# A change to a kernel

A Trainium2 kernel in raw Bass. Each change is traced through the code before it is run; then its result is given, and at the end why.

## The inputs

From the reference program:

~~~python
kernel_name = 'mk_seq_preln_d1_jaxref_r4_6bef95'
~~~

The reference program's inputs, by name, type and shape:

~~~text
L0_attn_x: float32 [16, 512, 256]
L0_attn_Wq: float32 [256, 256]
L0_attn_bq: float32 [256]
L0_attn_Wk: float32 [256, 256]
L0_attn_bk: float32 [256]
L0_attn_Wv: float32 [256, 256]
L0_attn_bv: float32 [256]
L0_attn_Wo: float32 [256, 256]
L0_attn_bo: float32 [256]
L0_attn_J_attn: float32 [16, 16, 16]
L0_attn_lambda_attn: float32 []
L0_ffn_ln_scale: float32 [256]
L0_ffn_ln_bias: float32 [256]
L0_ffn_gate_w: float32 [8, 256]
L0_ffn_Wg: float32 [8, 256, 512]
L0_ffn_Wu: float32 [8, 256, 512]
L0_ffn_Wd: float32 [8, 512, 256]
L0_ffn_sWg: float32 [256, 512]
L0_ffn_sWu: float32 [256, 512]
L0_ffn_sWd: float32 [512, 256]
~~~

## The kernel

This version passes the check below. Parts that the changes do not touch are left out, as marked.

~~~python
import concourse.bass as bass
from concourse import mybir
from contextlib import ExitStack
F32 = mybir.dt.float32
F32R = mybir.dt.float32r
BF16 = mybir.dt.bfloat16
I32 = mybir.dt.int32
ALU = mybir.AluOpType
ACT = mybir.ActivationFunctionType
AX = mybir.AxisListType
P = 128
NB, S, D = 16, 512, 256
H, HD = 16, 16
KT = D // P
TT = S // P
NT = NB * TT
HG = 4
G = H // HG
PG = P // HD
NE, INTER = 8, 512
IT = INTER // P
EPS = 1e-5
MASK = -1e30
LOWEST = -3e38
NSLOT = 2 * NT + NE - 1
ZR = 3
EARLY = 4
LEAD = 8
STEPS = G * TT
STRIP = 2 * HD
# ... lines 31 to 37 stand in the diff
        self.i, self.off, self.pace = i, off, pace
        self.v = off if isinstance(i, int) and i == 0 else i * pace + off
        self.par = off % 2
        self.quad = off % 4
        self.fixed = isinstance(i, int)
    def plus(self, k):
        return Batch(self.i, self.off + k, self.pace)
    def half(self):
        return self.off // 2 if self.fixed else self.i * (self.pace // 2) + self.off // 2
    def at_least(self, n):
        return (not self.fixed) or self.off >= n
    def at_most(self, n):
        return (not self.fixed) or self.off <= n
def over_batches(eng, batch):
# ... lines 52 to 77 left out
    for at, (step, pl, kind, j, rel) in enumerate(PIECES):
# ... lines 79 to 85 left out
        for _, _, kind, j, rel in reversed(PIECES[:upto]):
# ... lines 87 to 89 left out
def build(nc, x, wqT, bq, wkT, bk, wvT, bv, woT, bo, J, lam, lns, lnb, gwT, Wg, Wu, Wd, sWg, sWu, sWd, out):
# ... lines 91 to 94 left out
    x1_d = nc.dram_tensor("x1_d", [NB, P, TT, D], F32, kind="Internal").ap()
    ys_d = nc.dram_tensor("ys_d", [NT, P, D], F32, kind="Internal").ap()
    xs_d = nc.dram_tensor("xs_d", [NSLOT * P, XW], F32, kind="Internal").ap()
    y2_d = nc.dram_tensor("y2_d", [(NSLOT + 2 * NT) * P, D], F32, kind="Internal").ap()
    top = ExitStack()
    with top:
        def sbt(ctx, name, shape, dt=F32):
            return ctx.enter_context(nc.sbuf_tensor(name, shape, dt))
        ident = sbt(top, "ident", [P, P])
        mv2 = sbt(top, "mv2", [P, NT, 2])
        eps = sbt(top, "eps", [P, 1])
        rstd2 = sbt(top, "rstd2", [P, NT])
        slot_e = sbt(top, "slot_e", [1, NSLOT], I32)
        shared = [sbt(top, name, [P, 2, KT * INTER], F32R) for name in ("swg", "swu", "swd")]
        kept = sbt(top, "kept", [P, 2, KT, S], F32R)
        xs_zeroed = top.enter_context(nc.semaphore("xs_zeroed"))
        with ExitStack() as mid:
            ones = sbt(mid, "ones", [P, P])
            gws = sbt(mid, "gws", [P, KT, NE])
            gwb = sbt(mid, "gwb", [P, KT, NE])
            lgT = sbt(mid, "lgT", [P, NB, P])
            with ExitStack() as c:
                attention_stage(nc, c, sbt, x_v, wqT, bq, wkT, bk, wvT, bv, woT, bo, J, lam,
                                rec_d, x1_d, xs_d, ident, ones, mv2, eps, xs_zeroed,
                                lns, lnb, gwT, gws, gwb, lgT, Wg, Wu, Wd, whi_d, wlo_d, (sWg, sWu, sWd), shared)
            pos = sbt(mid, "pos", [P, NT, 2], I32)
# ... lines 121 to 129 stand in the diff
            combine_stage(nc, c, sbt, shared, kept, x1_d, y2_d, ys_d, out, ident, mv2, rstd2)
def attention_stage(nc, ctx, sbt, x_v, wqT, bq, wkT, bk, wvT, bv, woT, bo, J, lam,
                    rec_d, x1_d, xs_d, ident, ones, mv2, eps, xs_zeroed,
                    lns, lnb, gwT, gws, gwb, lgT, Wg, Wu, Wd, whi_d, wlo_d, shared_weights, shared):
    def sb(name, shape, dt=F32):
        return sbt(ctx, name, shape, dt)
    def sem(name):
        return ctx.enter_context(nc.semaphore(name))
    wq = sb("wq", [P, KT, D])
    wk = sb("wk", [P, KT, D])
    wv = sb("wv", [P, KT, D])
    wo = sb("wo", [P, KT, D])
    bq_c = sb("bq_c", [P, 2])
# ... lines 143 to 158 left out
    with nc.cleanup_on_exit(), ExitStack() as c1:
# ... lines 160 to 163 left out
        s_w = nc.alloc_semaphore("s_w")
        s_j = nc.alloc_semaphore("s_j")
        s_x = [nc.alloc_semaphore(f"s_x{r}") for r in range(EARLY)]
        s_kz = nc.alloc_semaphore("s_kz")
        s_jz = nc.alloc_semaphore("s_jz")
        s_id0 = nc.alloc_semaphore("s_id0")
        s_id = nc.alloc_semaphore("s_id")
        s_st = nc.alloc_semaphore("s_st")
        s_ag = nc.alloc_semaphore("s_ag")
        s_ep = nc.alloc_semaphore("s_ep")
        s_sq = nc.alloc_semaphore("s_sq")
        s_r0 = nc.alloc_semaphore("s_r0")
        block = c1.enter_context(nc.Block())
        @block.sync
        def _(sp):
            sp.dma_start(xs1[:, 0], x_v[0]).then_inc(s_x[0], 16)
            sp.wait_ge(s_jz, 1)
            for h in range(H):
                r = (h % PG) * HD
                sp.dma_start(jb[r:r + HD, h // PG, r:r + HD], J[h]).then_inc(s_j, 16)
            for r in range(1, EARLY):
                sp.dma_start(xs1[:, r], x_v[r]).then_inc(s_x[r], 16)
            sp.wait_ge(s_w, 16 * 16)
            sp.wait_ge(s_j, 16 * H)
        @block.scalar
        def _(act):
# ... lines 190 to 194 left out
            act.dma_start(lam_b[:], lam.rearrange("(o n) -> o n", o=1).to_broadcast([P, 1])).then_inc(s_w, 16)
            act.wait_ge(s_ep, 1)
            act.wait_ge(s_ag, TT)
            nc.scalar.activation(rstd1[:, 0:TT], mv1[:, 0:TT, 1], ACT.Sqrt, bias=eps[:, 0:1]).then_inc(s_sq, 1)
# ... lines 199 to 209 left out
        def _(pool):
# ... lines 211 to 235 left out
        def _(dve):
# ... lines 237 to 280 left out
    ps_rows = [ctx.enter_context(nc.psum_tensor(f"ps_rows{r}", [P, S], F32)) for r in range(3)]
    ps_cols = [ctx.enter_context(nc.psum_tensor(f"ps_cols{r}", [P, S], F32)) for r in range(3)]
    ps_o = ctx.enter_context(nc.psum_tensor("ps_o", [P, S], F32))
    ps_m = ctx.enter_context(nc.psum_tensor("ps_m", [P, S], F32))
# ... lines 285 to 341 left out
    block = ctx.enter_context(nc.Block())
    @block.tensor
    def _(pe):
# ... lines 345 to 633 left out
        dve.nop(nofuse=True).then_inc(xn_ready, 1)
# ... lines 635 to 678 left out
    def _(sp):
# ... lines 680 to 793 left out
class SharedExpert:
    def __init__(self, nc, ctx, sbt, tag, base, count, turned, weights, kept, x1_d, ys_d, ident, mv2, rstd2):
        def sb(name, shape, dt=F32):
            return sbt(ctx, name + tag, shape, dt)
        def sem(name):
            return ctx.enter_context(nc.semaphore(name + tag))
        self.nc, self.base, self.count, self.weights = nc, base, count, weights
        self.x1_d, self.ys_d, self.ident, self.mv2, self.rstd2 = x1_d, ys_d, ident, mv2, rstd2
# ... lines 802 to 806 left out
        self.turned = turned
# ... lines 808 to 813 left out
        self.ps_t = [ctx.enter_context(nc.psum_tensor(f"ps_t{r}" + tag, [P, S], F32)) for r in range(2)]
        self.ps_g = [ctx.enter_context(nc.psum_tensor(f"ps_g{r}" + tag, [P, S], F32)) for r in range(2)]
        self.ps_u = [ctx.enter_context(nc.psum_tensor(f"ps_u{r}" + tag, [P, S], F32)) for r in range(2)]
        self.ps_y = [ctx.enter_context(nc.psum_tensor(f"ps_y{r}" + tag, [P, 2, D], F32)) for r in range(2)]
# ... lines 818 to 831 left out
        self.y_stored = [sem(f"y_stored{r}") for r in range(2)]
        self.a_store = 32 if base == 0 else 16
    def has(self, s):
        return s.at_least(0) and s.at_most(self.count - 1)
# ... lines 836 to 841 left out
    def load(self, eng, s):
        if not self.has(s):
            return
        if s.at_least(2):
            eng.wait_ge(self.y_taken, (s.v - 1) * 2)
            eng.nop(nofuse=True)
        eng.dma_start(self.x1[:, s.par], self.batch_of(self.x1_d, s)).then_inc(self.x1_loaded[s.par], 16)
    def load_in(self, eng, s):
        if not self.turns(s):
            return
        if s.at_least(self.turned[0] + 1):
            eng.wait_ge(self.x2_ready, s.v - self.turned[0])
            eng.nop(nofuse=True)
        eng.dma_start(self.xin[:], self.batch_of(self.x1_d, s)).then_inc(self.xin_loaded, 16)
    def store(self, eng, s):
        if not self.has(s):
            return
        ys_v = self.ys_d.rearrange("(c t) p d -> c p t d", t=TT)
        for j in range(2):
            eng.wait_ge(self.y_taken, s.v * 2 + j + 1)
            eng.nop(nofuse=True)
            eng.dma_start(self.batch_of(ys_v, s)[:, 2 * j:2 * j + 2], self.ysb[:, s.par, j]).then_inc(self.y_stored[s.par], 16)
    def transposes(self, pe, s):
        if not self.turns(s):
            return
        nc = self.nc
        n = s.v - self.turned[0]
        pe.wait_ge(self.x2_ready, n + 1)
        for k in range(KT):
            if n:
                pe.wait_ge(self.xt_lo, (n - 1) * KT + k + 1)
            for t in range(TT):
                mm = nc.tensor.transpose(self.ps_t[k][:, t * P:(t + 1) * P], self.x2[:, s.par, t, k * P:(k + 1) * P], self.ident[:])
            mm.then_inc(self.xt_ready, 1)
    def gate_up(self, pe, s, i):
        nc = self.nc
        if i == 0 and s.v >= self.turned[0]:
            pe.wait_ge(self.xt_lo, (s.v - self.turned[0] + 1) * KT)
        for w, bank, freed, done in ((self.wg, self.ps_g, self.sg_ready, self.g_ready),
                                     (self.wu, self.ps_u, self.h_ready, self.u_ready)):
            if i >= 2 or s.at_least(1):
                pe.wait_ge(freed, s.v * IT + i - 1)
            for at, (wp, xp) in enumerate(PART_PAIRS):
                for k in range(KT):
                    mm = nc.tensor.matmul(bank[i % 2][:], w[:, wp, k, i * P:(i + 1) * P], self.x2T[self.slot_of(s)][:, xp, k],
                                          start=at == 0 and k == 0, stop=at == 2 and k == KT - 1)
            mm.then_inc(done, 1)
    def down(self, pe, s):
        nc = self.nc
        pe.wait_ge(self.h_lo, s.v * IT + IT)
        for j in range(2):
            if s.at_least(1):
                pe.wait_ge(self.y_taken, s.v * 2 + j - 1)
            for tt in range(2):
                t = 2 * j + tt
                for at, (hp, wp) in enumerate(PART_PAIRS):
                    for i in range(IT):
# ... lines 899 to 908 stand in the diff
        if self.has(s):
            self.gate_up(pe, s, 2)
            self.gate_up(pe, s, 3)
    def copies(self, act, s):
        if not self.turns(s):
            return
        for k in range(KT):
            act.wait_ge(self.xt_ready, (s.v - self.turned[0]) * KT + k + 1)
            if s.at_least(2):
                act.wait_ge(self.u_ready, (s.v - 1) * IT)
            self.nc.scalar.activation(self.x2T[self.slot_of(s)][:, 0, k], self.ps_t[k][:], ACT.Copy).then_inc(self.xt_hi, 1)
    def scalar_round(self, act, s, beside):
        if not self.has(s):
            return
        for i in range(IT):
            act.wait_ge(self.g_ready, s.v * IT + i + 1)
            if i >= 2 or s.at_least(1):
                act.wait_ge(self.h_ready, s.v * IT + i - 1)
            self.nc.scalar.activation(self.sg[:, i % 2], self.ps_g[i % 2][:], ACT.Silu).then_inc(self.sg_ready, 1)
            if i:
                self.upper(act, s, i - 1)
            if i == 1:
                self.copies(act, s.plus(1))
            if i < IT - 1:
                beside(s, i)
        self.upper(act, s, IT - 1)
        beside(s, IT - 1)
    def upper(self, act, s, i):
        act.wait_ge(self.h_ready, s.v * IT + i + 1)
        if s.at_least(2):
            act.wait_ge(self.y_ready, (s.v - 1) * 2)
        self.nc.scalar.activation(self.hT[:, s.par, 0, i], self.h[:, i % 2], ACT.Copy).then_inc(self.h_hi, 1)
    def norm(self, dve, s):
        if not self.turns(s):
            return
        n = s.v - self.turned[0]
        dve.wait_ge(self.xin_loaded, (n + 1) * 16)
        if n >= 2:
            dve.wait_ge(self.xt_ready, (n - 1) * KT)
        for t in range(TT):
            at = (s.v + self.base) * TT + t
            if s.fixed:
                m, rs = self.mv2[:, at, 0:1], self.rstd2[:, at:at + 1]
            else:
                m, rs = self.mv2[:, bass.ds(at, 1), 0], self.rstd2[:, bass.ds(at, 1)]
            a = self.nc.vector.tensor_scalar(self.x2[:, s.par, t], self.xin[:, t], m, rs, ALU.subtract, ALU.mult)
        a.then_inc(self.x2_ready, 1)
    def product(self, dve, s, i):
        dve.wait_ge(self.u_ready, s.v * IT + i + 1)
        dve.wait_ge(self.sg_ready, s.v * IT + i + 1)
        if i >= 2 or s.at_least(1):
            dve.wait_ge(self.h_lo, s.v * IT + i - 1)
        self.nc.vector.tensor_tensor(self.h[:, i % 2], self.sg[:, i % 2], self.ps_u[i % 2][:], ALU.mult)\
            .then_inc(self.h_ready, 1)
    def lower(self, dve, s, i):
        dve.wait_ge(self.h_hi, s.v * IT + i + 1)
        self.nc.vector.tensor_tensor(self.hT[:, s.par, 1, i], self.h[:, i % 2], self.hT[:, s.par, 0, i].bitcast(F32), ALU.subtract)\
            .then_inc(self.h_lo, 1)
    def lower_rows(self, dve, s):
        if not self.turns(s):
            return
        slot = self.slot_of(s)
        for k in range(KT):
            dve.wait_ge(self.xt_hi, (s.v - self.turned[0]) * KT + k + 1)
            self.nc.vector.tensor_tensor(self.x2T[slot][:, 1, k], self.ps_t[k][:], self.x2T[slot][:, 0, k].bitcast(F32),
                                         ALU.subtract).then_inc(self.xt_lo, 1)
    def outputs(self, dve, s):
        dve.wait_ge(self.x1_loaded[s.par], (s.half() + 1) * 16)
        for j in range(2):
            dve.wait_ge(self.y_ready, s.v * 2 + j + 1)
            if s.at_least(2) and j == 0:
                dve.wait_ge(self.y_stored[s.par], s.half() * self.a_store)
            self.nc.vector.tensor_tensor(self.ysb[:, s.par, j], self.ps_y[j][:], self.x1[:, s.par, 2 * j:2 * j + 2], ALU.add)\
                .then_inc(self.y_taken, 1)
    def vector_unit(self, dve, s, i):
        if i == 2 and self.has(s.plus(-1)):
            self.outputs(dve, s.plus(-1))
        if self.has(s):
            self.product(dve, s, i)
        if i and self.has(s):
            self.lower(dve, s, i - 1)
        if i == 1 and self.has(s):
# ... lines 991 to 1001 stand in the diff
    sgb = sb("sgb", [P, 2, NE])
    a = sb("ra", [P, NT, NE])
    b = sb("rb", [P, NT, NE])
    prob = sb("prob", [P, NT, NE])
    oh = [sb(f"oh{r}", [P, NT, NE]) for r in range(2)]
    rank = sb("rank", [P, NT, NE])
    m1 = sb("m1", [P, NT])
    m2 = sb("m2", [P, NT])
    cc = sb("cc", [P, NT])
    desc = sb("desc", [P, NE])
    one64 = sb("one64", [P, NT])
    tot = sb("tot", [P, NE])
    toti = sb("toti", [P, NE], I32)
    incl = sb("incl", [P, NE])
    base = sb("base", [P, NE])
    start = sb("start", [1, NSLOT])
# ... lines 1018 to 1027 stand in the diff
    sums_ready = sem("sums_ready")
# ... lines 1029 to 1065 stand in the diff
        nc.gpsimd.iota(desc[:], pattern=[[-1, NE]], base=NE, channel_multiplier=0,
                       allow_small_or_imprecise_dtypes=True).then_inc(iotas, 1)
        nc.gpsimd.iota(place[:, :, :, 0].rearrange("p (b t) r -> p b t r", t=TT), pattern=[[S, NB], [1, TT], [NT * P, 2]], base=NSLOT * P,
# ... lines 1069 to 1081 stand in the diff
            return ap.unsqueeze(1).to_broadcast([P, NT, NE])
        def tt(o, x, y, op):
# ... lines 1084 to 1240 stand in the diff
    def sem(name):
        return ctx.enter_context(nc.semaphore(name))
    GU = KT * INTER
    w_hi = sb("w_hi", [P, NE, 3, GU], F32R)
    w_lo = sb("w_lo", [P, NE, 3, GU], BF16)
    xr = sb("xr", [P, 2, XW])
    to = sb("to", [P, 4, 1], I32)
    spare = sb("spare", [P, NSLOT])
    share = sb("share", [P, 4, 1])
    x_hi = sb("x_hi", [P, 2, KT, P], F32R)
    x_lo = sb("x_lo", [P, 2, KT, P], F32R)
    x_bf = sb("x_bf", [P, 2, KT, P], BF16)
    sg = sb("sg_e", [P, 2, INTER])
    h = sb("h_e", [P, 2, INTER])
    h_hi = sb("h_hi", [P, 2, IT, P], F32R)
# ... lines 1256 to 1258 left out
    ps_x = ctx.enter_context(nc.psum_tensor("ps_x", [P, KT, P], F32))
    ps_g = ctx.enter_context(nc.psum_tensor("ps_ge", [P, INTER], F32))
    ps_u = ctx.enter_context(nc.psum_tensor("ps_ue", [P, INTER], F32))
    ps_h = ctx.enter_context(nc.psum_tensor("ps_h", [P, IT, P], F32))
    ps_y = [ctx.enter_context(nc.psum_tensor(f"ps_ye{r}", [P, D], F32)) for r in range(2)]
# ... lines 1264 to 1283 left out
    y_stored = [sem(f"ye_stored{r}") for r in range(2)]
    block = ctx.enter_context(nc.Block())
# ... lines 1286 to 1299 left out
    def _(sp):
        for e in range(NE):
            sp.dma_start(w_hi[:, e].bitcast(F32), whi_d[e].rearrange("p m k n -> p m (k n)")).then_inc(w_loaded, 16)
            sp.dma_start(w_lo[:, e], wlo_d[e].rearrange("p m k n -> p m (k n)")).then_inc(w_loaded, 16)
            sp.wait_ge(w_loaded, (e + 1) * 32)
            sp.nop(nofuse=True).then_inc(w_ready, 1)
    @block.gpsimd
    def _(pool):
# ... lines 1308 to 1311 left out
        def step(s):
            if exists(s) and s.at_most(NSLOT - 3):
                pool.wait_ge(tx_ready, s.v + 1)
                pool.nop(nofuse=True)
                pool.wait_ge(to_ready, s.v + 1)
                pool.nop(nofuse=True)
                pool.wait_ge(share_ready, s.v + 1)
                pool.nop(nofuse=True)
                pool.dma_start(xr[:, s.par], rows_of(xs_v, s.plus(2))).then_inc(x_loaded[s.par], 16)
            if exists(s.plus(-2)):
                d = s.plus(-2)
                pool.wait_ge(y_taken, d.v + 1)
                pool.nop(nofuse=True)
                nc.gpsimd.indirect_dma_start(y2_d[:, :], bass.IndirectOffsetOnAxis(ap=to[:, d.quad], axis=0), y[:, d.par], None)\
                    .then_inc(y_stored[d.par], 16)
# ... lines 1327 to 1330 left out
    def _(pe):
# ... lines 1332 to 1334 left out
        def product(bank, n, hi, lo, bf, m, e, ready, count):
            width = GU // n
            w = [t[:, bass.ds(e, 1), m].rearrange("p o n -> p (o n)") for t in (w_hi, w_lo)]
            for at, (part, side) in enumerate(((hi, 0), (bf, 1), (lo, 0))):
                if ready:
                    pe.wait_ge(ready[at], count)
                for k in range(n):
                    mm = nc.tensor.matmul(bank, part[:, k], w[side][:, k * width:(k + 1) * width],
                                          start=at == 0 and k == 0, stop=at == 2 and k == n - 1)
            return mm
        def turn_rows(s):
# ... lines 1346 to 1349 left out
            for k in range(KT):
                mm = nc.tensor.transpose(ps_x[:, k], xr[:, s.par, k * P:(k + 1) * P], ident[:])
# ... lines 1352 to 1362 left out
        def turn_hidden(s):
# ... lines 1364 to 1367 left out
            for k in range(IT):
                mm = nc.tensor.transpose(ps_h[:, k], h[:, s.par, k * P:(k + 1) * P], ident[:])
# ... lines 1370 to 1375 left out
        def step(s):
            if exists(s):
                e = expert(s)
                gate(s, e)
            if exists(s.plus(-2)):
                e_down = expert(s.plus(-2))
            if exists(s.plus(-1)):
                turn_hidden(s.plus(-1))
            if exists(s.plus(-2)):
                down(s.plus(-2), e_down)
            if s.at_most(NSLOT - 2):
                turn_rows(s.plus(1))
            if exists(s):
                up(s, e)
# ... lines 1390 to 1392 left out
    def _(act):
        def take_rows(s):
# ... lines 1395 to 1397 left out
            nc.scalar.activation(x_hi[:, s.par], ps_x[:], ACT.Copy).then_inc(xh_ready, 1)
            act.wait_ge(xh_ready, s.v + 1)
            nc.scalar.activation(x_bf[:, s.par], x_hi[:, s.par].bitcast(F32), ACT.Copy).then_inc(xb_ready, 1)
        def step(s):
            if exists(s):
# ... lines 1403 to 1405 left out
                nc.scalar.activation(sg[:, s.par], ps_g[:], ACT.Silu).then_inc(sg_ready, 1)
            if exists(s.plus(-1)):
# ... lines 1408 to 1411 left out
                nc.scalar.activation(h_hi[:, d.par], ps_h[:], ACT.Copy).then_inc(hh_ready, 1)
                act.wait_ge(hh_ready, d.v + 1)
                nc.scalar.activation(h_bf[:, d.par], h_hi[:, d.par].bitcast(F32), ACT.Copy).then_inc(hb_ready, 1)
# ... lines 1415 to 1419 left out
    def _(dve):
# ... lines 1421 to 1425 left out
        def step(s):
# ... lines 1427 to 1432 left out
            if exists(s.plus(-2)):
                d = s.plus(-2)
                dve.wait_ge(y_ready, d.v + 1)
                if d.at_least(2):
                    dve.wait_ge(y_stored[d.par], d.half() * 16)
                dve.wait_ge(share_ready, d.v + 1)
                dve.nop(nofuse=True)
                nc.vector.tensor_scalar(y[:, d.par], ps_y[d.par][:], share[:, d.quad], None, ALU.mult).then_inc(y_taken, 1)
            if s.at_most(NSLOT - 2):
                take_rows(s.plus(1))
            if exists(s):
# ... lines 1444 to 1447 left out
                nc.vector.tensor_tensor(h[:, s.par], sg[:, s.par], ps_u[:], ALU.mult).then_inc(h_ready, 1)
            if s.at_most(NSLOT - 2):
                destination(s.plus(1))
        def destination(s):
            if s.at_least(4):
                dve.wait_ge(y_stored[s.par], s.half() * 16 - 16)
            own = spare[:, s.off:s.off + 1] if s.fixed else spare[:, bass.ds(s.v, 1)]
            nc.vector.tensor_copy(share[:, s.quad], xr[:, s.par, D + 1:D + 2]).then_inc(share_ready, 1)
            nc.vector.tensor_tensor(to[:, s.quad], xr[:, s.par, D:D + 1], own, ALU.max).then_inc(to_ready, 1)
        dve.wait_ge(spare_ready, 1)
        take_rows(Batch(0, 0))
        destination(Batch(0, 0))
        over_slots(dve, step)
def combine_stage(nc, ctx, sbt, shared, kept, x1_d, y2_d, ys_d, out, ident, mv2, rstd2):
# ... lines 1462 to 1468 stand in the diff
    loaded = [sem(f"loaded{r}") for r in range(RING)]
    stored = [sem(f"stored{r}") for r in range(RING)]
    own_loaded = [sem(f"own_loaded{r}") for r in range(2)]
    final_done = sem("final_done")
    own_done = sem("own_done")
    se = SharedExpert(nc, ctx, sbt, "_2", BASE, OWN, (1, OWN - 1), shared, kept, x1_d, ys_d, ident, mv2, rstd2)
    block = ctx.enter_context(nc.Block())
    ys_v = ys_d.rearrange("(b t) p d -> b p t d", t=TT)
    y2_v = y2_d[NSLOT * P:, :].rearrange("(r b p t) d -> b p r t d", r=2, b=NB, p=P)
    out_v = out.rearrange("b (t p) d -> b p t d", p=P)
    @block.sync
    def _(sp):
        def load_rows(b):
            r = b % RING
            if b >= RING:
                sp.wait_ge(final_done, (b - RING + 1) * 2)
            sp.dma_start(yr[:, r], y2_v[b]).then_inc(loaded[r], 16)
# ... lines 1486 to 1494 stand in the diff
            sp.dma_start(yo[:, o % 2], y2_v[BASE + o]).then_inc(own_loaded[o % 2], 16)
        def store_own(o):
            sp.wait_ge(own_done, (o + 1) * 2)
            sp.dma_start(out_v[BASE + o], se.ysb[:, o % 2].rearrange("p j t d -> p (j t) d")).then_inc(se.y_stored[o % 2], 16)
        se.load_in(sp, Batch(0, 1))
        se.load(sp, Batch(0, 0))
# ... lines 1501 to 1525 stand in the diff
            sp.wait_ge(se.y_stored[r], (OWN + 1 - r) // 2 * 16)
    @block.gpsimd
    def _(pool):
        for b in range(BASE):
            r = b % RING
            pool.wait_ge(loaded[r], (b // RING + 1) * 32)
# ... lines 1532 to 1537 stand in the diff
            se.tensor_round(pe, Batch(0, s))
    @block.scalar
    def _(act):
        for s in range(OWN + 1):
            se.scalar_round(act, Batch(0, s), lambda s, i: None)
    @block.vector
    def _(dve):
        def own_final(o):
            dve.wait_ge(own_loaded[o % 2], (o // 2 + 1) * 16)
            dve.wait_ge(se.y_taken, o * 2 + 2)
            y = se.ysb[:, o % 2].rearrange("p j t d -> p (j t) d")
            nc.vector.tensor_tensor(y, y, yo[:, o % 2, 0], ALU.add).then_inc(own_done, 1)
            dve.wait_ge(own_done, o * 2 + 1)
            nc.vector.tensor_tensor(y, y, yo[:, o % 2, 1], ALU.add).then_inc(own_done, 1)
        se.norm(dve, Batch(0, 1))
# ... lines 1553 to 1559 left out
def kernel(**inputs):
# ... lines 1561 to 1567 left out
    turned = {"L0_attn_Wq", "L0_attn_Wk", "L0_attn_Wv", "L0_attn_Wo", "L0_ffn_gate_w"}
# ... lines 1569 to 1583 left out
~~~

## The check

Each version is built for the chip and then run in the instruction-level simulator with its race detector on. The run must end, and the outputs must be finite and agree with the reference within bounds. A version can fail by a data race, a semaphore race, a deadlock, NaN or inf, wrong values, a read of memory that it has not written, or a refusal by the build. The simulator fills memory that was never written with NaN and refuses most reads of bytes that still belong to an earlier tile. The race detector takes semaphore waits and drains, with what follows from them, as order. Queue order serves between TensorE's matmuls and transposes, except in the row-tile case below; on another engine it does not order a compute instruction's write after an earlier compute instruction's read, whatever the distance. It also counts as data races, when nothing orders them, two engines on one PSUM bank and 32-partition quadrant, reads included; two matmuls from different row tiles of one tiling mode into one bank and quadrant; and two Pool instructions in which different Q7 cores both read or both write the same 16 partitions, the cores being counted from each operand's start partition. A wait on an engine's compute instruction covers its earlier compute instructions. Most reads of SBUF or PSUM bytes last written under another tensor's name are refused, padding included.

## Change 1, to the kernel above

~~~diff
--- before.py
+++ after.py
@@ -31,7 +31,7 @@
 STATISTIC_STEPS = (0, 2, 4, 6, 8, 10)
 SPLIT_STEPS = (3, 5, 8, 9, 11, 12)
 PROLOGUE, TAIL = -1, NB
-SHARED_FIRST = 11
+SHARED_FIRST = 13
 XW = D + 16
 class Batch:
     def __init__(self, i, off, pace=2):
@@ -121,9 +121,8 @@
             nmr = sbt(mid, "nmr", [P, NT])
             place = sbt(mid, "place", [P, NT, 2, 2])
             with nc.cleanup_on_exit(), ExitStack() as c:
-                route_stage(nc, c, sbt, ident, ones, mv2, eps, rstd2, nmr, place, lgT, gws, gwb, pos, slot_e)
-            with ExitStack() as c:
-                scatter_stage(nc, c, sbt, shared, kept, x1_d, ys_d, xs_d, ident, mv2, rstd2, nmr, place, pos)
+                front_stage(nc, c, sbt, shared, kept, x1_d, ys_d, xs_d, ident, ones, mv2, eps, rstd2, nmr, place, lgT, gws, gwb,
+                            pos, slot_e)
         with ExitStack() as c:
             expert_stage(nc, c, sbt, whi_d, wlo_d, xs_d, y2_d, ident, slot_e)
         with ExitStack() as c:
@@ -899,10 +898,14 @@
                         mm = nc.tensor.matmul(self.ps_y[j][:, tt], self.hT[:, s.par, hp, i, t * P:(t + 1) * P], self.wd[:, wp, i],
                                               start=at == 0 and i == 0, stop=at == 2 and i == IT - 1)
             mm.then_inc(self.y_ready, 1)
-    def tensor_round(self, pe, s):
+    def tensor_round(self, pe, s, beside=None, before_turn=None):
         if self.has(s):
             self.gate_up(pe, s, 0)
+            if beside:
+                beside()
             self.gate_up(pe, s, 1)
+            if before_turn:
+                before_turn()
             self.transposes(pe, s.plus(1))
         if self.has(s.plus(-1)):
             self.down(pe, s.plus(-1))
@@ -991,11 +994,15 @@
             self.lower_rows(dve, s.plus(1))
         if i == 3:
             self.norm(dve, s.plus(2))
-def route_stage(nc, ctx, sbt, ident, ones, mv2, eps, rstd2, nmr, place, lgT, gws, gwb, pos, slot_e):
+def front_stage(nc, ctx, sbt, shared, kept, x1_d, ys_d, xs_d, ident, ones, mv2, eps, rstd2, nmr, place, lgT, gws, gwb, pos, slot_e):
+    FIRST, RING, AHEAD, RANK_AT, ROWS_AT = SHARED_FIRST, 8, 3, 2, 4
+    A_ROUND = (2, 2, 2, 1)
     def sb(name, shape, dt=F32):
         return sbt(ctx, name, shape, dt)
     def sem(name):
-        return nc.alloc_semaphore(name)
+        return ctx.enter_context(nc.semaphore(name))
+    row = [sb(f"row{q}", [P, 2, XW]) for q in range(RING)]
+    xw = sb("xw", [P, AHEAD, TT, D])
     rr = sb("rr", [P, NT])
     v3 = sb("v3", [P, NT])
     lower = sb("lower", [P, P])
@@ -1018,10 +1025,10 @@
     cmp_ = sb("cmp_", [1, NSLOT, NE])
     cnt = sb("cnt", [1, NSLOT])
     logits = sb("logits", [P, NT, NE])
-    ps_l = [ctx.enter_context(nc.psum_tensor(f"ps_l{q}", [P, NB // 4, P], F32)) for q in range(4)]
-    ps_s = ctx.enter_context(nc.psum_tensor("ps_s", [P, 2, NE], F32))
-    ps_r = ctx.enter_context(nc.psum_tensor("ps_r", [P, NT, NE], F32))
-    ps_n = ctx.enter_context(nc.psum_tensor("ps_n", [P, NT, NE], F32))
+    cleared = sem("cleared")
+    xw_loaded = [sem(f"xw_loaded{r}") for r in range(AHEAD)]
+    normed = sem("normed")
+    scattered = [sem(f"scattered{q}") for q in range(RING)]
     filled = sem("filled")
     lower_ready = sem("lower_ready")
     iotas = sem("iotas")
@@ -1029,37 +1036,101 @@
     turned = sem("turned")
     chosen = sem("chosen")
     ranked = sem("ranked")
+    rank_taken = sem("rank_taken")
     chain = sem("chain")
     root = sem("root")
     v3_ready = sem("v3_ready")
     exp_in = sem("exp_in")
     exp_out = sem("exp_out")
     pos_ready = sem("pos_ready")
+    se = SharedExpert(nc, ctx, sbt, "_1", 0, FIRST, (0, FIRST), shared, kept, x1_d, ys_d, ident, mv2, rstd2)
     block = ctx.enter_context(nc.Block())
+    ps_s = se.ps_y[0][:, 0, 0:2 * NE].rearrange("p (c e) -> p c e", c=2)
+    ps_l = [bank[:].rearrange("p (b t) -> p b t", t=P) for bank in (*se.ps_g, *se.ps_u)]
+    ps_r, ps_n = (bank[:].rearrange("p (t e) -> p t e", e=NE) for bank in se.ps_t)
+    def tiles_of(s, i):
+        n = sum(A_ROUND)
+        first = (s.off - ROWS_AT) * n + sum(A_ROUND[:i])
+        many = A_ROUND[i] if s.off < FIRST - 1 else NT
+        return range(max(first, 0), min(first + many, NT)) if s.off >= ROWS_AT else range(0)
+    @block.sync
+    def _(sp):
+        def load_rows(bt):
+            if bt >= AHEAD:
+                sp.wait_ge(normed, (bt - AHEAD + 1) * TT * 2)
+            sp.dma_start(xw[:, bt % AHEAD], x1_d[bt]).then_inc(xw_loaded[bt % AHEAD], 16)
+        se.load_in(sp, Batch(0, 0))
+        se.load_in(sp, Batch(0, 1))
+        se.load(sp, Batch(0, 0))
+        se.load(sp, Batch(0, 1))
+        se.load_in(sp, Batch(0, 2))
+        for bt in range(AHEAD):
+            load_rows(bt)
+        loaded = AHEAD
+        for s in range(FIRST + 1):
+            if s >= 1:
+                se.load_in(sp, Batch(0, s + 2))
+            se.store(sp, Batch(0, s - 1))
+            if s >= 1:
+                se.load(sp, Batch(0, s + 1))
+            while loaded < NB and (loaded - AHEAD + 1) * TT <= (s - ROWS_AT) * sum(A_ROUND) + A_ROUND[0]:
+                load_rows(loaded)
+                loaded += 1
+        for bt in range(loaded, NB):
+            load_rows(bt)
+        for r in range(2):
+            sp.wait_ge(se.y_stored[r], (FIRST + 1 - r) // 2 * 32)
     @block.tensor
     def _(pe):
         for c, w in enumerate((gws, gwb)):
             for k in range(KT):
                 mm = nc.tensor.matmul(ps_s[:, c], ones[:], w[:, k], start=k == 0, stop=k == KT - 1)
         mm.then_inc(sums_ready, 1)
-        for b in range(NB):
-            mm = nc.tensor.transpose(ps_l[b // 4][:, b % 4], lgT[:, b], ident[:])
+        for bt in range(NB):
+            mm = nc.tensor.transpose(ps_l[bt // 4][:, bt % 4], lgT[:, bt], ident[:])
         mm.then_inc(turned, 1)
-        pe.wait_ge(chosen, 1)
-        pe.wait_ge(lower_ready, 1)
-        nc.tensor.matmul(ps_r[:].rearrange("p t e -> p (t e)"), lower[:], rank[:].rearrange("p t e -> p (t e)"), start=True, stop=True)
-        nc.tensor.matmul(ps_n[:].rearrange("p t e -> p (t e)"), ones[:], rank[:].rearrange("p t e -> p (t e)"), start=True, stop=True)\
-            .then_inc(ranked, 1)
+        def ranks():
+            pe.wait_ge(chosen, 1)
+            pe.wait_ge(lower_ready, 1)
+            nc.tensor.matmul(ps_r.rearrange("p t e -> p (t e)"), lower[:], rank[:].rearrange("p t e -> p (t e)"), start=True, stop=True)
+            nc.tensor.matmul(ps_n.rearrange("p t e -> p (t e)"), ones[:], rank[:].rearrange("p t e -> p (t e)"), start=True, stop=True)\
+                .then_inc(ranked, 1)
+        def ranks_taken():
+            pe.wait_ge(rank_taken, 1)
+        se.transposes(pe, Batch(0, 0))
+        for s in range(FIRST + 1):
+            if s == RANK_AT:
+                se.tensor_round(pe, Batch(0, s), ranks, ranks_taken)
+            else:
+                se.tensor_round(pe, Batch(0, s))
     @block.scalar
     def _(act):
+        def norm_rows(s, i):
+            for t in tiles_of(s, i):
+                bt, q = t // TT, t % RING
+                if t % TT == 0:
+                    act.wait_ge(xw_loaded[bt % AHEAD], (bt // AHEAD + 1) * 16)
+                if t == 0:
+                    act.wait_ge(cleared, RING)
+                if t >= RING:
+                    act.wait_ge(scattered[q], t // RING * 32)
+                nc.scalar.activation(row[q][:, :, 0:D], xw[:, bt % AHEAD, t % TT].unsqueeze(1).to_broadcast([P, 2, D]), ACT.Identity,
+                                     bias=nmr[:, t:t + 1], scale=rstd2[:, t:t + 1]).then_inc(normed, 1)
+                nc.scalar.activation(row[q][:, :, D:D + 2], place[:, t], ACT.Copy).then_inc(normed, 1)
         nc.scalar.activation(rstd2[:], mv2[:, :, 1], ACT.Sqrt, bias=eps[:, 0:1]).then_inc(root, 1)
         act.wait_ge(v3_ready, 1)
         nc.scalar.activation(rr[:], v3[:], ACT.Sqrt, bias=eps[:, 0:1]).then_inc(root, 1)
-        act.wait_ge(exp_in, 1)
-        nc.scalar.activation(prob[:], a[:], ACT.Exp).then_inc(exp_out, 1)
+        se.copies(act, Batch(0, 0))
+        for s in range(FIRST + 1):
+            se.scalar_round(act, Batch(0, s), norm_rows)
+            if s == 0:
+                act.wait_ge(exp_in, 1)
+                nc.scalar.activation(prob[:], a[:], ACT.Exp).then_inc(exp_out, 1)
     @block.gpsimd
     def _(pool):
         nc.gpsimd.memset(lower[:], 1.0).then_inc(filled, 1)
+        for q in range(RING):
+            nc.gpsimd.memset(row[q][:, :, D:XW], 0.0).then_inc(cleared, 1)
         pool.wait_ge(filled, 1)
         nc.gpsimd.affine_select(out=lower[:], in_=lower[:], compare_op=ALU.is_gt, fill=0.0, base=0,
                                 pattern=[[1, P]], channel_multiplier=-1).then_inc(lower_ready, 1)
@@ -1069,13 +1140,29 @@
                        channel_multiplier=TT, allow_small_or_imprecise_dtypes=True).then_inc(iotas, 1)
         nc.gpsimd.iota(start[:], pattern=[[P, NSLOT]], base=0, channel_multiplier=0,
                        allow_small_or_imprecise_dtypes=True).then_inc(iotas, 1)
+        pool.wait_ge(pos_ready, 2)
+        for t in range(NT):
+            q = t % RING
+            pool.wait_ge(normed, (t + 1) * 2)
+            for r in range(2):
+                nc.gpsimd.indirect_dma_start(xs_d[:, :], bass.IndirectOffsetOnAxis(ap=pos[:, t, r:r + 1], axis=0),
+                                             row[q][:, r], None).then_inc(scattered[q], 16)
+        for q in range(RING):
+            pool.wait_ge(scattered[q], (NT - q + RING - 1) // RING * 32)
     @block.vector
     def _(dve):
         n = [0]
+        units = [0]
         def then(ins):
             n[0] += 1
             ins.then_inc(chain, 1)
             dve.wait_ge(chain, n[0])
+        def beside():
+            s, i = divmod(units[0], IT)
+            units[0] += 1
+            se.vector_unit(dve, Batch(0, s), i)
+            if i == IT - 1 and se.has(Batch(0, s)):
+                se.lower(dve, Batch(0, s), IT - 1)
         def over_e(ap):
             return ap.unsqueeze(2).to_broadcast([P, NT, NE])
         def over_t(ap):
@@ -1084,157 +1171,93 @@
             return nc.vector.tensor_tensor(o, x, y, op)
         dve.wait_ge(root, 1)
         then(nc.vector.reciprocal(rstd2[:], rstd2[:]))
-        then(nc.vector.scalar_tensor_tensor(out=nmr[:], in0=mv2[:, :, 0], scalar=-1.0, in1=rstd2[:], op0=ALU.mult, op1=ALU.mult))
         then(tt(v3[:], mv2[:, :, 1], rstd2[:], ALU.mult))
         tt(v3[:], v3[:], rstd2[:], ALU.mult).then_inc(v3_ready, 1)
+        se.norm(dve, Batch(0, 0))
+        nc.vector.scalar_tensor_tensor(out=nmr[:], in0=mv2[:, :, 0], scalar=-1.0, in1=rstd2[:], op0=ALU.mult, op1=ALU.mult)
+        nc.vector.memset(one64[:], 1.0)
+        dve.wait_ge(sums_ready, 1)
+        nc.vector.tensor_copy(sgb[:], ps_s)
+        dve.wait_ge(turned, 1)
+        for q in range(4):
+            c = nc.vector.tensor_copy(logits[:, q * TT * TT:(q + 1) * TT * TT].rearrange("p (b t) e -> p b t e", t=TT),
+                                      ps_l[q].rearrange("p b (t e) -> p b t e", t=TT)[:, :, :, 0:NE])
+        then(c)
+        se.lower_rows(dve, Batch(0, 0))
+        se.norm(dve, Batch(0, 1))
         dve.wait_ge(root, 2)
         then(nc.vector.reciprocal(rr[:], rr[:]))
         then(tt(rr[:], rr[:], rstd2[:], ALU.mult))
-        dve.wait_ge(sums_ready, 1)
-        then(nc.vector.tensor_copy(sgb[:], ps_s[:]))
-        then(nc.vector.memset(one64[:], 1.0))
-        dve.wait_ge(turned, 1)
-        for q in range(4):
-            c = nc.vector.tensor_copy(logits[:, q * TT * TT:(q + 1) * TT * TT].rearrange("p (b t) e -> p b t e", t=TT),
-                                      ps_l[q][:].rearrange("p b (t e) -> p b t e", t=TT)[:, :, :, 0:NE])
-        then(c)
         then(nc.vector.tensor_copy(m1[:], mv2[:, :, 0]))
+        beside()
         then(tt(a[:], over_e(m1[:]), over_t(sgb[:, 0]), ALU.mult))
         then(tt(a[:], logits[:], a[:], ALU.subtract))
         then(tt(a[:], a[:], over_e(rr[:]), ALU.mult))
+        beside()
         then(tt(a[:], a[:], over_t(sgb[:, 1]), ALU.add))
         then(nc.vector.tensor_reduce(m1[:], a[:], AX.X, ALU.max))
         tt(a[:], a[:], over_e(m1[:]), ALU.subtract).then_inc(exp_in, 1)
+        beside()
+        beside()
         dve.wait_ge(exp_out, 1)
         then(nc.vector.tensor_reduce(m1[:], prob[:], AX.X, ALU.add))
         then(nc.vector.reciprocal(m1[:], m1[:]))
         then(tt(prob[:], prob[:], over_e(m1[:]), ALU.mult))
         dve.wait_ge(iotas, 3)
+        beside()
         def choose(p, best, onehot):
             then(nc.vector.tensor_reduce(best[:], p[:], AX.X, ALU.max))
             then(tt(a[:], p[:], over_e(best[:]), ALU.is_equal))
             then(tt(a[:], a[:], over_t(desc[:]), ALU.mult))
+            beside()
             then(nc.vector.tensor_reduce(cc[:], a[:], AX.X, ALU.max))
             then(tt(onehot[:], over_t(desc[:]), over_e(cc[:]), ALU.is_equal))
         choose(prob, m1, oh[0])
         then(nc.vector.scalar_tensor_tensor(out=b[:], in0=oh[0][:], scalar=-2.0, in1=prob[:], op0=ALU.mult, op1=ALU.add))
         choose(b, m2, oh[1])
+        tt(rank[:], oh[0][:], oh[1][:], ALU.add).then_inc(chosen, 1)
+        beside()
+        assert units[0] == RANK_AT * IT
         then(tt(cc[:], m1[:], m2[:], ALU.add))
         then(nc.vector.tensor_scalar(cc[:], cc[:], EPS, None, ALU.add))
         then(nc.vector.reciprocal(cc[:], cc[:]))
         then(tt(place[:, :, 0, 1], m1[:], cc[:], ALU.mult))
         then(tt(place[:, :, 1, 1], m2[:], cc[:], ALU.mult))
-        tt(rank[:], oh[0][:], oh[1][:], ALU.add).then_inc(chosen, 1)
+        beside()
         dve.wait_ge(ranked, 1)
-        then(nc.vector.tensor_copy(b[:], ps_n[:]))
+        nc.vector.tensor_copy(b[:], ps_n)
+        then(nc.vector.tensor_copy(rank[:], ps_r))
+        nc.vector.nop(nofuse=True).then_inc(rank_taken, 1)
         for e in range(NE):
             s_ = nc.vector.tensor_tensor_scan(a[:, :, e], one64[:], b[:, :, e], 0.0, ALU.mult, ALU.add)
         then(s_)
+        beside()
         then(nc.vector.tensor_copy(tot[:], a[:, NT - 1]))
         then(tt(a[:], a[:], b[:], ALU.subtract))
-        then(tt(rank[:], a[:], ps_r[:], ALU.add))
+        then(tt(rank[:], a[:], rank[:], ALU.add))
+        beside()
         then(nc.vector.tensor_scalar(toti[:], tot[:], float(P - 1), None, ALU.add))
         then(nc.vector.tensor_scalar(toti[:], toti[:], 7, None, ALU.arith_shift_right))
         then(nc.vector.tensor_copy(tot[:], toti[:]))
         then(nc.vector.tensor_scalar(tot[:], tot[:], float(P), None, ALU.mult))
+        beside()
         then(nc.vector.tensor_tensor_scan(incl[:], one64[:, 0:NE], tot[:], 0.0, ALU.mult, ALU.add))
         then(tt(base[:], incl[:], tot[:], ALU.subtract))
         then(tt(rank[:], rank[:], over_t(base[:]), ALU.add))
+        beside()
         for r in range(2):
             then(tt(a[:], rank[:], oh[r][:], ALU.mult))
             then(nc.vector.tensor_reduce(cc[:], a[:], AX.X, ALU.add))
             nc.vector.tensor_copy(pos[:, :, r], cc[:]).then_inc(pos_ready, 1)
             dve.wait_ge(pos_ready, r + 1)
+            beside()
         then(tt(cmp_[:], start[:].unsqueeze(2).to_broadcast([1, NSLOT, NE]),
                 incl[0:1].unsqueeze(1).to_broadcast([1, NSLOT, NE]), ALU.is_ge))
+        beside()
         then(nc.vector.tensor_reduce(cnt[:], cmp_[:], AX.X, ALU.add))
         then(nc.vector.tensor_scalar(slot_e[:], cnt[:], float(NE - 1), None, ALU.min))
-def scatter_stage(nc, ctx, sbt, shared, kept, x1_d, ys_d, xs_d, ident, mv2, rstd2, nmr, place, pos):
-    FIRST, RING, AHEAD = SHARED_FIRST, 8, 3
-    A_ROUND = (1, 2, 1, 2)
-    row = [sbt(ctx, f"row{q}", [P, 2, XW]) for q in range(RING)]
-    xw = sbt(ctx, "xw", [P, AHEAD, TT, D])
-    cleared = ctx.enter_context(nc.semaphore("cleared"))
-    xw_loaded = [ctx.enter_context(nc.semaphore(f"xw_loaded{r}")) for r in range(AHEAD)]
-    normed = ctx.enter_context(nc.semaphore("normed"))
-    scattered = [ctx.enter_context(nc.semaphore(f"scattered{q}")) for q in range(RING)]
-    se = SharedExpert(nc, ctx, sbt, "_1", 0, FIRST, (0, FIRST), shared, kept, x1_d, ys_d, ident, mv2, rstd2)
-    block = ctx.enter_context(nc.Block())
-    def rounds(step):
-        for s in range(FIRST + 1):
-            step(Batch(0, s))
-    def tiles_of(s, i):
-        first = s.v * sum(A_ROUND) + sum(A_ROUND[:i])
-        return range(first, min(first + A_ROUND[i], NT))
-    @block.sync
-    def _(sp):
-        def load_rows(b):
-            if b >= AHEAD:
-                sp.wait_ge(normed, (b - AHEAD + 1) * TT * 2)
-            sp.dma_start(xw[:, b % AHEAD], x1_d[b]).then_inc(xw_loaded[b % AHEAD], 16)
-        se.load_in(sp, Batch(0, 0))
-        se.load_in(sp, Batch(0, 1))
-        for b in range(AHEAD):
-            load_rows(b)
-        se.load(sp, Batch(0, 0))
-        se.load(sp, Batch(0, 1))
-        se.load_in(sp, Batch(0, 2))
-        loaded = [AHEAD]
-        def step(s):
-            if s.at_least(1):
-                se.load_in(sp, s.plus(2))
-            se.store(sp, s.plus(-1))
-            if s.at_least(1):
-                se.load(sp, s.plus(1))
-            while loaded[0] < NB and (loaded[0] - AHEAD + 1) * TT <= s.v * sum(A_ROUND) + A_ROUND[0]:
-                load_rows(loaded[0])
-                loaded[0] += 1
-        rounds(step)
-        for r in range(2):
-            sp.wait_ge(se.y_stored[r], (FIRST + 1 - r) // 2 * 32)
-    @block.tensor
-    def _(pe):
-        se.transposes(pe, Batch(0, 0))
-        rounds(lambda s: se.tensor_round(pe, s))
-    @block.scalar
-    def _(act):
-        def norm_rows(s, i):
-            for t in tiles_of(s, i):
-                b, q = t // TT, t % RING
-                if t % TT == 0:
-                    act.wait_ge(xw_loaded[b % AHEAD], (b // AHEAD + 1) * 16)
-                if t == 0:
-                    act.wait_ge(cleared, RING)
-                if t >= RING:
-                    act.wait_ge(scattered[q], t // RING * 32)
-                nc.scalar.activation(row[q][:, :, 0:D], xw[:, b % AHEAD, t % TT].unsqueeze(1).to_broadcast([P, 2, D]), ACT.Identity,
-                                     bias=nmr[:, t:t + 1], scale=rstd2[:, t:t + 1]).then_inc(normed, 1)
-                nc.scalar.activation(row[q][:, :, D:D + 2], place[:, t], ACT.Copy).then_inc(normed, 1)
-        se.copies(act, Batch(0, 0))
-        rounds(lambda s: se.scalar_round(act, s, norm_rows))
-    @block.vector
-    def _(dve):
-        for q in range(RING):
-            nc.vector.memset(row[q][:, :, D:XW], 0.0).then_inc(cleared, 1)
-        se.norm(dve, Batch(0, 0))
-        se.lower_rows(dve, Batch(0, 0))
-        se.norm(dve, Batch(0, 1))
-        def step(s):
-            for i in range(IT):
-                se.vector_unit(dve, s, i)
-            if se.has(s):
-                se.lower(dve, s, IT - 1)
-        rounds(step)
-    @block.gpsimd
-    def _(pool):
-        for t in range(NT):
-            q = t % RING
-            pool.wait_ge(normed, (t + 1) * 2)
-            for r in range(2):
-                nc.gpsimd.indirect_dma_start(xs_d[:, :], bass.IndirectOffsetOnAxis(ap=pos[:, t, r:r + 1], axis=0),
-                                             row[q][:, r], None).then_inc(scattered[q], 16)
-        for q in range(RING):
-            pool.wait_ge(scattered[q], (NT - q + RING - 1) // RING * 32)
+        while units[0] < (FIRST + 1) * IT:
+            beside()
 def expert_stage(nc, ctx, sbt, whi_d, wlo_d, xs_d, y2_d, ident, slot_e):
     def sb(name, shape, dt=F32):
         return sbt(ctx, name, shape, dt)
@@ -1462,7 +1485,8 @@
     def sem(name):
         return ctx.enter_context(nc.semaphore(name))
     BASE, OWN = SHARED_FIRST, NB - SHARED_FIRST
-    RING = 3
+    RING = 4
+    assert OWN == 3
     acc = sbt(ctx, "acc", [P, RING, TT, D])
     yr = sbt(ctx, "yr", [P, RING, 2, TT, D])
     yo = sbt(ctx, "yo", [P, 2, 2, TT, D])
@@ -1486,9 +1510,6 @@
             if b >= RING:
                 sp.wait_ge(stored[r], b // RING * 16)
             sp.dma_start(acc[:, r], ys_v[b]).then_inc(loaded[r], 16)
-        def store(b):
-            sp.wait_ge(final_done, (b + 1) * 2)
-            sp.dma_start(out_v[b], acc[:, b % RING]).then_inc(stored[b % RING], 16)
         def load_own(o):
             if o >= 2:
                 sp.wait_ge(own_done, (o - 1) * 2)
@@ -1501,25 +1522,20 @@
         load_rows(0)
         se.load(sp, Batch(0, 1))
         se.load_in(sp, Batch(0, 2))
+        load_own(0)
         load_rows(1)
-        load_own(0)
-        for b in range(2, RING):
+        load_own(1)
+        load_rows(2)
+        for b in range(3, BASE):
             load_rows(b)
-        load_own(1)
-        held = 0
-        for s in range(OWN + 1):
-            if s >= 1:
-                se.load_in(sp, Batch(0, s + 2))
-            for _ in range(2 if s < OWN else BASE - held):
-                store(held)
-                if held + RING < BASE:
-                    load_rows(held + RING)
-                held += 1
-            if s >= 1:
-                store_own(s - 1)
-                se.load(sp, Batch(0, s + 1))
-                if s + 1 < OWN:
-                    load_own(s + 1)
+            if b == 6:
+                se.load(sp, Batch(0, 2))
+            if b == 8:
+                store_own(0)
+                load_own(2)
+            if b == 10:
+                store_own(1)
+        store_own(2)
         for r in range(RING):
             sp.wait_ge(stored[r], (BASE - r + RING - 1) // RING * 16)
         for r in range(2):
@@ -1532,6 +1548,8 @@
             nc.gpsimd.tensor_tensor(acc[:, r], acc[:, r], yr[:, r, 0], ALU.add).then_inc(final_done, 1)
             pool.wait_ge(final_done, b * 2 + 1)
             nc.gpsimd.tensor_tensor(acc[:, r], acc[:, r], yr[:, r, 1], ALU.add).then_inc(final_done, 1)
+            pool.wait_ge(final_done, b * 2 + 2)
+            pool.dma_start(out_v[b], acc[:, r]).then_inc(stored[r], 16)
     @block.tensor
     def _(pe):
         for s in range(OWN + 1):
~~~

### Trace

1. Hunks in order.
 - `SHARED_FIRST` goes 11 to 13, so the front shared expert owns batches 0..12 and the combine stage owns 3.
 - `route_stage` and `scatter_stage` become one `front_stage`.
 - `tensor_round` gains `beside` and `before_turn`.
 - Front buffers: `row`, `xw`; PSUM views `ps_s`, `ps_l`, `ps_r`, `ps_n` on the `se` banks; semaphores `cleared`, `xw_loaded`, `normed`, `scattered`, `rank_taken`; new `tiles_of`.
 - The sync, tensor, scalar, gpsimd and vector programs are interleaved.
 - Combine: `RING` 3 to 4, output stores moved to Pool, SP order rewritten.

2. PSUM views. `ps_l` covers `ps_g` and `ps_u`, `ps_s` covers part of `ps_y[0]`, and `ps_r`/`ps_n` cover `ps_t`. Does an expert matmul overwrite logits that are still unread? `gate_up(0, 0)` waits `xt_lo >= 2`. `lower_rows(0)` issues those increments after DVE's `ps_s` copy, its four `ps_l` copies and `then(c)`. The first write to `ps_g`, `ps_u` or `ps_y` therefore follows those reads. The views carry the `se` names, and 4 x 128 and 64 x 8 both equal 512 columns. Closed.

3. Rank matmuls. In round 2 they come after `gate_up(2, 0)`, which waits `xt_lo >= 6`, so batch 2's readers of `ps_t` are done. `transposes(3)` waits `rank_taken`, which is raised after `then(nc.vector.tensor_copy(rank[:], ps_r))` has been waited on; that wait also covers the `ps_n` copy. DVE overwrites `rank` only after `ranked`, so PE has finished reading it. Closed.

4. Does interleaving the DVE units with the routing deadlock early? Unit 0 follows the `m1` copy, unit 1 follows the scaling, and units 2 and 3 follow `exp_in`. ACT performs Exp after `scalar_round(0)`, whose last `upper` needs unit 3's `h_ready`; DVE waits `exp_out` only after unit 3. Unit 4 follows `iotas`, 5 and 6 lie inside the two `choose` calls, and 7 follows `chosen`, so the assert at 8 holds. Unit 8 needs `gate_up(2, 0)`, which PE issues before the ranks. Units 9 to 15 follow, and `pos_ready` reaches 2 before unit 14, ahead of round 4. No cycle here.

5. Early Pool and ACT order. ACT's first row write waits `cleared >= 8`, which is eight Pool memsets. DVE waited `iotas >= 3` before writing the gate half of `place`, and ACT's round 4 follows DVE through `h_ready`. Writes of `nmr` and `place` are ordered before `norm_rows`. Pool starts its scatters after `pos_ready >= 2`. Closed.

6. The tile schedule. The sum of `A_ROUND` is 7 and `ROWS_AT` is 4.
 - Round 4 covers tiles 0..6; round 5 covers 7..13; round 11 starts at 49 and covers 49..55.
 - In round 12, `s.off < FIRST - 1` is 12 < 12, which is false, so `many = NT`.
 - Then `tiles_of(12, 0)` is `range(56, 64)`: eight tiles in the first call. `tiles_of(12, 1)` would be `range(58, 64)`, a repeat.
 Two questions follow: are the rows for tiles 56..63 loaded when the first call needs them, and do the repeats race with the scatters?

7. Loads, by hand. SP adds batches in step s while `(loaded - 2) * 4 <= (s - 4) * 7 + 2`.
 - Step 4: 4 <= 2 fails. Step 5: 4 and 8 <= 9, so batches 3 and 4 load.
 - Round 5's tile 12 (batch 3) is in `beside(5, 2)`. SP reaches that load after `store(4)`, which needs DVE's `outputs(4)` at unit (5, 2). That needs ACT only through its i = 1 Silu, `upper` and copies. No cycle.
 - Step 11: the bound is 51. `loaded` = 14 gives 48, so batch 14 loads; `loaded` = 15 gives 52, so batch 15 does not.
 - Step 12: the bound is 58, so batch 15 loads there, after `se.store(sp, Batch(0, 11))`.

8. Round 12 on ACT. `scalar_round` at i = 0 issues the Silu, skips `upper`, and calls `beside(s, 0)`. Tiles 56..59 use batch 14, already loaded. Tile 60 is the first of batch 15: `act.wait_ge(xw_loaded[0], (15 // 3 + 1) * 16)` asks for 96. Slot 0 receives batches 0, 3, 6, 9, 12 and 15, so without batch 15 the count is 80. ACT stops at tile 60, before the Silu of i = 1.

9. What does SP need in order to load batch 15? In step 12, `store(11)` waits `y_taken >= 11 * 2 + 1`, which is 23. Batch 11's `y_taken` increments come from `outputs(11)`, called only `if i == 2` in DVE unit (12, 2). DVE executes unit (12, 1) before it, where `product` waits `sg_ready >= 12 * 4 + 1 + 1`, which is 50. ACT has supplied 49: 48 from rounds 0..11 plus i = 0 of round 12. The 50th is the Silu standing behind tile 60.

10. Can anything break that ring? SP's trailing `for bt in range(loaded, NB)` comes after the whole loop. The `while` guard at step 11 cannot reach 52. PE may run ahead, yet it does not increment `sg_ready`, `y_taken` or `xw_loaded`. The ring is ACT (tile 60) to SP (`store(11)`) to DVE (unit (12, 1)) to ACT (Silu i = 1). All counts are fixed, so it closes on every schedule.

11. The repeated tiles. `beside(12, 1)` would rewrite `row[2]` for tile 58 after waiting only `scattered[2] >= 224`, which is tile 50's count, while tile 58's own scatter may be reading. That would be an unordered write, but ACT never gets past tile 60 of the first call, so it is not reached.

12. Combine, briefly. With `RING` 4, `load_rows(b)` waits `final_done` and `stored[r]` from four batches back. Pool's store follows its own `final_done` wait, and store and reload share the slot semaphore in order. `OWN` = 3 gives `load(2)`, `load_own(2)` and three `store_own` calls. Nothing there precedes the front stage.

13. Weighing. The early interleaving and PSUM sharing close on their waits. The certain fault is round 12: ACT asks for batch 15 one SP step too soon, and SP's step waits on work behind that request. The forecast is a hang, ahead of the possible row race.

Verdict before the run: it deadlocks (chance of passing: 4 in 100).

### Result

The version deadlocked.

~~~text
DeadlockException: Deadlock detected!
simulate(): machine quiescent with 29 timeline(s) still parked — deadlock:
  core 0 I-16473: parked on SemWait { wait: SyncWait { sync_type: semaphore, id: 205, ant_name: Some("y_taken_1"), wait_mode: sem_ge_imm, wait_value: Some(23), wait_reg: None }, receive_overhead_ns: 0 }
  core 0 I-18001: parked on SemWait { wait: SyncWait { sync_type: semaphore, id: 200, ant_name: Some("sg_ready_1"), wait_mode: sem_ge_imm, wait_value: Some(50), wait_reg: None }, receive_overhead_ns: 29 }
  core 0 I-18616: parked on SemWait { wait: SyncWait { sync_type: semaphore, id: 165, ant_name: Some("xw_loaded0"), wait_mode: sem_ge_imm, wait_value: Some(96), wait_reg: None }, receive_overhead_ns: 4 }
  core 0 I-19132: parked on SemWait { wait: SyncWait { sync_type: semaphore, id: 168, ant_name: Some("normed"), wait_mode: sem_ge_imm, wait_value: Some(122), wait_reg: None }, receive_overhead_ns: 8 }
  core 0 I-19785: parked on SemWa
~~~

## Trying a fix

Step 9 found this fault: SP is parked on `y_taken_1` at 23, DVE on `sg_ready_1` at 50, ACT on `xw_loaded0` at 96. Pool's `normed` at 122 is tile 60's scatter. The repair must grant the remainder only to the round's last call, which also removes step 11's repeats.

~~~diff
--- before.py
+++ after.py
@@ -1052,5 +1052,5 @@
         n = sum(A_ROUND)
         first = (s.off - ROWS_AT) * n + sum(A_ROUND[:i])
-        many = A_ROUND[i] if s.off < FIRST - 1 else NT
+        many = A_ROUND[i] if s.off < FIRST - 1 or i < IT - 1 else NT
         return range(max(first, 0), min(first + many, NT)) if s.off >= ROWS_AT else range(0)
     @block.sync
~~~

Round 12 becomes tiles 56-57, 58-59, 60-61 and 62-63, each once. Tile 60 then follows the Silu of i = 2, so DVE can finish unit (12, 1), run `outputs(11)` and release `store(11)` and batch 15's load. Earlier rounds keep their calls. The memory and the number of semaphores do not change. The remaining risk is a fault in the combine stage, which the hang kept from running; its printed waits appear to close, though some of its DVE lines are left out. Chance of passing: 88 in 100.

The patched version stopped with an error in the simulator.

~~~text
RuntimeError: Attempt to wait on semaphore #163 y_ready_2 but uncleared and last updated by rstd1_ready
~~~

### A second try, on top of the first

The first fault is gone: the run passes round 12, and the combine stage shows a second fault it hid. `y_ready_2` waits on number 163, still holding `rstd1_ready`'s count. The printed numbers suggest how: `xw_loaded0` 165 to `normed` 168 put `cleared` at 164, so numbers are likely handed out onwards and 163 returns at the wrap. `route_stage` drew its semaphores with `nc.alloc_semaphore` under `nc.cleanup_on_exit()`. The change made that `ctx.enter_context(nc.semaphore(name))`, likely released before the cleanup, so uncleared; `rank_taken` and two more ring semaphores in combine add to the demand. The repair must give cleared numbers back after the front stage. Its own `sem` can: all 27 lie inside the cleanup scope, whereas `SharedExpert` also serves combine, which has none.

~~~diff
--- before.py
+++ after.py
@@ -1001,5 +1001,5 @@
         return sbt(ctx, name, shape, dt)
     def sem(name):
-        return ctx.enter_context(nc.semaphore(name))
+        return nc.alloc_semaphore(name)
     row = [sb(f"row{q}", [P, 2, XW]) for q in range(RING)]
     xw = sb("xw", [P, AHEAD, TT, D])
~~~

The cleanup clears the front stage's 27 own semaphores and should let the later stages draw on them before stale numbers. The passing kernel recycled its routing semaphores by the same call. Their DMA counts are waited out before the block ends: ACT takes every `xw_loaded`, Pool the last `scattered`. The risk is the allocator's order: cleaned numbers might queue behind the attention stage's. A combine fault not yet reached is the smaller one. Chance of passing: 80 in 100.

The patched version passed the check.

The last try passed, so both repairs together satisfy the check; the patched version was not run on a chip. The patch cures both faults and keeps the merged stage, the 13 batches and the ring of four; it gives up only scoped release of the front stage's own 27 semaphores. That numbers are handed out onwards, and that released ones return uncleared, rests on left-out allocator code. By its name `rstd1_ready` belongs to the attention stage, whose semaphores neither edit touches; that the combine stage now draws cleared numbers in place of such stale ones is inferred from the pass. The first edit alone did not pass, and the second was not run alone.

## Why change 1 failed

The deciding rule comes from the code: each queue runs in its written order and the semaphore counts are fixed, so a wait placed before the work that its own producer needs never ends. Before the change no round's first call took more than one tile, and no catch-all call existed. The Trainium skill's page on debugging hangs lists unsatisfiable semaphore waits as a cause, so a chip would hang too (not run).

The second rule is the simulator's, by its message: a semaphore number that passes to a new name while still holding the earlier name's count must be cleared before it is waited on. An `at least` wait on a stale count could pass too early. The routing semaphores were protected by `nc.alloc_semaphore` inside `nc.cleanup_on_exit()`. The combine stage depends on what earlier stages hand back. The allocation hunk plays no part in the hang, only in this second fault.

The trace in hindsight. The forecast was right and for the real cause; steps 7 to 10 decided it. Step 11's second fault, the repeated tiles, stood in the failing version but was never reached; the patched version lacks it, since its four ranges in round 12 are disjoint. The first try's run settles steps 4 and 7: the front stage ran through to combine. The trace did not weigh the change of `sem` in the front stage, which step 1 lists only as new semaphores, and the hang hid its effect. The combine order in step 12 was not run in the failing version; the patched version kept it and passed.

To carry over. When per-round work is rescheduled with a catch-all last round, enumerate that round's items call by call and check that the loads they wait for are not issued behind a store that needs the same engine's later instructions. When stages are merged, check also that every semaphore number that a later stage reuses has been cleared first.
